# A change to a kernel

A Trainium2 kernel in raw Bass. Each change is traced through the code before it is run; then its result is given, and at the end why.

## The inputs

From the reference program:

~~~python
kernel_name = 'mk_macaron_d1_jaxref_r4_fb0402'
_drawn_inputs = setup_inputs
def setup_inputs(seed: int=0):
    np.random.seed(seed)
    _w = jnp.asarray
    def _L0_attn_setup():
        import jax, jax.numpy as jnp
        import numpy as np
        DIM_EMB = 256
        NUM_HEADS = 16
        DIM_HEAD = DIM_EMB // NUM_HEADS
        key = jax.random.key(seed)
        k1, k2, k3 = jax.random.split(key, 3)
        x = jax.random.normal(k1, (4, 512, DIM_EMB), dtype=jnp.float32)
        w_qkv = jax.random.normal(k2, (3 * NUM_HEADS * DIM_HEAD, DIM_EMB), dtype=jnp.float32) * DIM_EMB ** (-0.5)
        w_out = jax.random.normal(k3, (DIM_EMB, NUM_HEADS * DIM_HEAD), dtype=jnp.float32) * (NUM_HEADS * DIM_HEAD) ** (-0.5)
        return {'x': x, 'w_qkv': w_qkv, 'w_out': w_out}
    _L0_attn_in = _L0_attn_setup()
    def _L0_ffn_setup():
        import jax, jax.numpy as jnp
        import numpy as np
        BLOCK = 16
        _GRID = jnp.array([0.0, 0.5, 1.0, 1.5, 2.0, 3.0, 4.0, 6.0], dtype=jnp.float32)
        _MID = jnp.array([0.25, 0.75, 1.25, 1.75, 2.5, 3.5, 5.0], dtype=jnp.float32)
        def fp4_quant_dequant(x):
            shape = x.shape
            xb = x.reshape(shape[:-1] + (shape[-1] // BLOCK, BLOCK))
            scale = jnp.max(jnp.abs(xb), axis=-1, keepdims=True) / 6.0
            scale = jnp.maximum(scale, jnp.float32(1e-12))
            xn = xb / scale
            idx = jnp.searchsorted(_MID, jnp.abs(xn))
            q = _GRID[idx] * jnp.sign(xn) * scale
            return q.reshape(shape)
        def fp4_linear(x, w):
            xq = fp4_quant_dequant(x)
            wq = fp4_quant_dequant(w)
            return jnp.einsum('bsk,nk->bsn', xq, wq)
        key = jax.random.key(seed)
        k1, k2, k3, k4 = jax.random.split(key, 4)
        H, I = (256, 704)
        x = jax.random.normal(k1, (4, 1024, H), dtype=jnp.float32)
        w_gate = jax.random.normal(k2, (I, H), dtype=jnp.float32) * 0.02
        w_up = jax.random.normal(k3, (I, H), dtype=jnp.float32) * 0.02
        w_down = jax.random.normal(k4, (H, I), dtype=jnp.float32) * 0.02
        return {'x': x, 'w_gate': w_gate, 'w_up': w_up, 'w_down': w_down}
    _L0_ffn_in = _L0_ffn_setup()
    _d = {'L0_attn_x': _L0_attn_in['x'], 'L0_attn_w_qkv': _L0_attn_in['w_qkv'], 'L0_attn_w_out': _L0_attn_in['w_out'], 'L0_ffn_w_gate': _L0_ffn_in['w_gate'], 'L0_ffn_w_up': _L0_ffn_in['w_up'], 'L0_ffn_w_down': _L0_ffn_in['w_down']}
    _x0 = _d['L0_attn_x']
    _d['L0_attn_x'] = jax.random.normal(jax.random.fold_in(jax.random.key(seed), 1), (4, 2048, 256), dtype=_x0.dtype)
    del _x0
    return _d
def setup_inputs(seed=0):
    import zlib
    import numpy as np
    out = dict(_drawn_inputs(seed))
    spreads = {}
    factors = {}
    for name, (base, spread) in spreads.items():
        noise = np.random.default_rng([zlib.crc32(name.encode()), seed]).standard_normal(out[name].shape)
        drawn = base * np.exp(spread * noise) if base else spread * noise
        out[name] = jnp.asarray(drawn.astype(out[name].dtype))
    for name, factor in factors.items():
        out[name] = (out[name] * factor).astype(out[name].dtype)
    return out
~~~

## The kernel

This version passes the check below. Parts that the changes do not touch are left out, as marked.

~~~python
from contextlib import ExitStack
import numpy as np
import concourse.bass as bass
from concourse import mybir
ALU = mybir.AluOpType
ACT = mybir.ActivationFunctionType
AX = mybir.AxisListType
F32 = mybir.dt.float32
F16 = mybir.dt.float16
I32 = mybir.dt.int32
P = 128
D = 256
I = 704
H = 16
DH = 16
B, S = 4, 2048
KT = S // P
NT = B * KT
# ... lines 19 to 23 left out
HALF_ROWS = I - EVEN * P
EPS = 1e-5
CHUNK = 4
# ... lines 27 to 34 left out
def spread(scale, width):
    return scale.unsqueeze(2).broadcast_to([P, width // BLK, BLK])
def staged(eng, step, n, back, ahead, unroll=2):
    lo = -(-(back + 2) // unroll) * unroll
    hi = lo + (n - ahead - lo) // unroll * unroll
    for i in range(-ahead, lo):
        step(i, i % unroll, lambda k, i=i: 0 <= i + k < n)
    with eng.Fori(lo, hi - unroll + 1, unroll) as i:
        for u in range(unroll):
            step(i + u, u, lambda k: True)
    for i in range(hi, n + back):
        step(i, i % unroll, lambda k, i=i: 0 <= i + k < n)
def batches(eng, body):
    body(0)
    with eng.Fori(1, B) as b:
        body(b)
PARTS = 2
PAIRS = 3 * DH
NEG = 3
ROWS = NEG + PAIRS
MAX_ROW = 64
LOADS = 4
# ... lines 57 to 59 left out
GROUP = P // DH
OUT_MOVES = 8
def load_head(sp, m, Q, K, n, row, loaded, lo=0, hi=LOADS):
    q, k = (m.qk_parts[s].rearrange("a (g d) t -> a g d t", d=DH) for s in range(2))
    moves = ((Q, 0, 2, q[0:1, n].broadcast_to([2, DH, S])), (K, 0, 2, k[0:2, n]), (Q, 2, 1, q[1:2, n]), (K, 2, 1, k[0:1, n]))
    for to, at, times, ap in moves[lo:hi]:
        sp.dma_start(to[row + at * DH:row + (at + times) * DH, :], ap).then_inc(loaded, 16)
class Memory:
    def group(self, n):
        return self.first_group[:] if n == 0 else self.va[:, (n - 1) * S:n * S]
def store_head(sp, m, g):
    n, h = g // GROUP, g % GROUP
    rows = m.group(n)
    for c in range(4):
        sp.dma_start(rows[h * DH:(h + 1) * DH, c * 512:(c + 1) * 512], m.OT[32 * c:32 * c + DH, :]).then_inc(m.out_moved, 16)
        sp.dma_start(m.denom[h * DH + 4 * c:h * DH + 4 * (c + 1), :],
                     m.OT[32 * c + DH:32 * c + DH + 1, :].rearrange("o (j q) -> o j q", q=P)).then_inc(m.out_moved, 16)
def spread_denominators(sp, m, n):
    sp.wait_ge(m.denom_inverted, n + 1)
    sp.dma_start(m.denom_home.rearrange("h (p q) -> (h p) q", q=P), m.denom[:]).then_inc(m.denom_stored, 16)
    sp.wait_ge(m.denom_stored, 16 * (n + 1))
    if n > 0:
        sp.wait_ge(m.out_scaled, 4 * n)
    for h in range(GROUP):
        sp.dma_start(m.factor[h * DH:(h + 1) * DH, :], m.denom_home[h:h + 1, :].broadcast_to([DH, S])).then_inc(m.factor_loaded, 16)
# ... lines 85 to 96 stand in the diff
    with ExitStack() as ctx:
        def sb(name, shape, dt=F32):
            return ctx.enter_context(nc.sbuf_tensor(name, shape, dt))
        def sem(name):
            return ctx.enter_context(nc.semaphore(name))
        gu = sb("w_raw", [P, W1])[:]
        gu3 = gu.rearrange("p (r d) -> p r d", d=D)
        qkv_raw = sb("qkv_raw", [P, 6, D])
        out_raw = sb("out_raw", [P, KD, D])
        scaled = m.va[:, 0:W1]
        rounder = m.va[:, W1:2 * W1]
        NB = W1 // BLK
        W0 = I // P * D
        amax, scale, inv = (sb(n, [P, NB]) for n in ("w_amax", "w_scale", "w_inv"))
        ps = ctx.enter_context(nc.psum_tensor("w_ps", [P, 8, 512], F32))
        gate_loaded, up_loaded, proj_loaded = (sem(n) for n in ("gate_w_loaded", "up_w_loaded", "proj_w_loaded"))
        half = I - (I // P) * P
        full = I // P
        ident_zero, ident_ready = sem("ident_zero"), sem("ident_ready")
        dve_step = sem("w_dve_step")
        gu_quantised = sem("gate_up_quantised")
        turned, kept = sem("w_turned"), sem("w_kept")
        jobs = []
        for k in range(KD):
            for r in range(0, 6, 4):
                n = min(4, 6 - r)
                jobs.append(([qkv_raw[:, r + j, k * P:(k + 1) * P] for j in range(n)],
                             m.w_qkvT[:, k, r * P:(r + n) * P], P))
            jobs.append(([out_raw[:, j, k * P:(k + 1) * P] for j in range(KD)], m.w_outT[:, k, :], P))
        first_quantised = len(jobs)
        for k in range(KD):
            for r in range(0, GU, 4):
                n = min(4, GU - r)
                jobs.append(([gu3[:, r + j, k * P:(k + 1) * P] for j in range(n)],
                             m.w_guT[:, k, r * P:(r + n) * P], P))
        with nc.Block() as block:
            @block.sync
            def _(sp):
                def load_x(n):
                    lo, hi, loaded = m.x_pieces[n]
                    b = lo // KT
                    sp.dma_start(m.x[:, lo:hi, :], x[b].rearrange("(p k) d -> p k d", k=KT)[:, lo - b * KT:hi - b * KT, :]).then_inc(loaded, 16)
                sp.dma_start(gu3[:, 0:full, :], w_gate[0:full * P, :].rearrange("(r p) d -> p r d", p=P)).then_inc(gate_loaded, 16)
                load_x(0)
                sp.dma_start(gu3[0:half, full, :], w_gate[full * P:I, :]).then_inc(up_loaded, 16)
                sp.dma_start(gu3[half:P, full, :], w_up[0:half, :]).then_inc(up_loaded, 16)
                sp.dma_start(gu3[:, full + 1:GU, :], w_up[half:I, :].rearrange("(r p) d -> p r d", p=P)).then_inc(up_loaded, 16)
# ... lines 144 to 149 left out
            def _(pool):
# ... lines 151 to 157 left out
            def _(pe):
                pe.wait_ge(ident_ready, 2)
                pe.wait_ge(proj_loaded, 32)
                for j, (pieces, _, rows) in enumerate(jobs):
# ... lines 162 to 165 left out
                    for k, piece in enumerate(pieces):
                        last = nc.tensor.transpose(ps[0:rows, j % 8, k * P:(k + 1) * P], piece, m.ident[:])
                    last.then_inc(turned, 1)
            @block.scalar
            def _(act):
                for j, (pieces, to, rows) in enumerate(jobs):
# ... lines 172 to 174 left out
                    nc.scalar.copy(to, ps[0:rows, j % 8, 0:len(pieces) * P]).then_inc(kept, 1)
                norm.roots(act, 1, FIRST, KT)
            @block.vector
            def _(dve):
# ... lines 179 to 185 left out
                def quantise(lo, hi, quantised):
                    at = slice(lo // BLK, hi // BLK)
                    r, s, M = gu[:, lo:hi], scaled[:, lo:hi], rounder[:, lo:hi]
                    nc.vector.tensor_scalar(scale[:, at], amax[:, at], 1.0 / 6.0, TINY, ALU.mult, ALU.max).then_inc(dve_step, 1)
# ... lines 190 to 197 left out
                    nc.vector.tensor_tensor(blocks_of(r), blocks_of(s), spread(scale[:, at], hi - lo), ALU.mult).then_inc(quantised, 1)
                dve.wait_ge(gate_loaded, 16)
                largest(0, W0)
                _, _, x_loaded = m.x_pieces[0]
# ... lines 202 to 211 left out
                _, _, x_loaded = m.x_pieces[1]
# ... lines 213 to 218 left out
class FirstLead:
# ... lines 220 to 222 left out
    def __init__(self, nc, m, norm, ctx):
        self.nc, self.m = nc, m
        self.starts = {lo: loaded for lo, _, loaded in m.x_pieces[2:]}
        self.late = LateNorm(nc, m, norm, KT, 2, self.x_ready, True)
        self.dn_step, self.dn_quantised, self.dn_turned, self.dn_kept, self.half_copied = (
            ctx.enter_context(nc.semaphore(n)) for n in ("dn_w_step", "dn_quantised", "dn_w_turned", "dn_w_kept", "w_half_copied"))
        W = KD * I
        self.raw, self.scaled, self.rounder = m.dn_raw, m.va[:, 0:W], m.va[:, W:2 * W]
        self.amax, self.scale, self.inv = (m.va[:, 2 * W + k * (W // BLK):2 * W + (k + 1) * (W // BLK)] for k in range(3))
# ... lines 232 to 236 left out
    def chunks(self, job):
        return range(2 * job, min(2 * job + 2, PAIR))
    def rows(self, c):
# ... lines 240 to 262 left out
    def scalar_end(self, act, i):
        for job in range(*self.KEEPS.get(i, (0, 0))):
            act.wait_ge(self.dn_turned, job + 1)
            for k, c in enumerate(self.chunks(job)):
                rows = self.rows(c)
                self.nc.scalar.copy(self.m.w_dnT[0:rows, c, :], self.banks[job % 2][0:rows, k * D:(k + 1) * D]).then_inc(self.dn_kept, 1)
    def tensor(self, pe, step):
        step(-1)
    def turn_down(self, pe, i):
        dn3 = self.raw.rearrange("p (r i) -> p r i", i=I)
        for job in range(*self.TURNS[i]):
# ... lines 274 to 277 left out
            for k, c in enumerate(self.chunks(job)):
                rows = self.rows(c)
# ... lines 280 to 296 left out
        self.link(dve, nc.vector.tensor_reduce(self.amax, blocks_of(self.raw), AX.X, ALU.max, apply_absolute_value=True), 1)
# ... lines 298 to 326 left out
class Norm:
    VAR_STEPS, ALL_STEPS = 7, 12
    def __init__(self, nc, m, ctx, tag, home):
        self.nc, self.m = nc, m
        self.mean, self.diff, self.var, self.root, self.corr = (home[:, k * NT:(k + 1) * NT] for k in range(5))
        self.step, self.rooted, self.done, self.stats_in = (
            ctx.enter_context(nc.semaphore(f"{n}_{tag}")) for n in ("norm_step", "rooted", "normed", "stats_in"))
# ... lines 334 to 337 left out
        nc, at = self.nc, slice(lo, hi)
# ... lines 339 to 351 left out
        nc, at = self.nc, slice(lo, hi)
# ... lines 353 to 360 left out
class LateNorm:
    PER_STEP, START = 2, 2
    def __init__(self, nc, m, norm, second, counted, x_ready, first_rooted):
        self.nc, self.m, self.norm, self.x_ready = nc, m, norm, x_ready
        self.second, self.counted, self.first_rooted = second, counted, first_rooted
        middle = second + KT
        self.groups = {1: (second - (KT if second > KT else KT - FIRST), second, -1)}
        for n, lo, hi in ((2, second, middle), (3, middle, NT)):
            self.groups[n] = (lo, hi, self.START + (hi - 1 - second) // self.PER_STEP)
# ... lines 370 to 378 left out
        for n, (lo, hi, last) in self.groups.items():
# ... lines 380 to 384 left out
    def scalar(self, act, i):
        if i == -1 and not self.first_rooted:
            self.norm.roots(act, 1, *self.groups[1][0:2])
        for n in (2, 3):
            lo, hi, last = self.groups[n]
            if i == last + 1:
                self.norm.roots(act, n, lo, hi)
class NormAhead:
    LO, HI = 0, 3 * KT
    AMAX_AT, SCALES_AT = 36, 40
    def __init__(self, nc, m, norm, ctx, w_qkv, amax_home):
        self.nc, self.m, self.norm = nc, m, norm
        self.w_qkv, self.amax_home = w_qkv, amax_home
        self.raw_loaded, self.amax_ready, self.amax_stored, self.amax_spread, self.scale_step = (
            ctx.enter_context(nc.semaphore(n)) for n in ("qk_raw_loaded", "qk_amax_ready", "qk_amax_stored", "qk_amax_spread", "qk_scale_step"))
        home = m.va[:, 4 * S:5 * S]
        self.raw = home[:, 0:4 * D].rearrange("p (r d) -> p r d", d=D)
        self.spread = home[:, 4 * D:6 * D]
        small = home[:, 6 * D:]
        self.amax = small[:, 0:4]
        self.largest, self.power, self.factor = (small[:, 2 * H * k + 4:2 * H * (k + 1) + 4] for k in range(3))
# ... lines 406 to 411 left out
    def scales(self, dve, k):
# ... lines 413 to 432 left out
        if k > 6:
            c, a = (k - 7) // 2, (k - 7) % 2
            part = blocks_of(m.w_qkvT[:, c, a * D:(a + 1) * D])
# ... lines 436 to 456 left out
        last = nc.scalar.activation(m.y[:, j, :], m.x[:, t, :], ACT.Identity, bias=m.shift[:, t:t + 1], scale=m.rstd[:, t:t + 1])
    last.then_inc(m.y_ready, 1)
def ffn_phase(nc, m, tag, out, lead=None, tail=None):
    with ExitStack() as ctx:
        def sb(name, shape, dt=F32):
            return ctx.enter_context(nc.sbuf_tensor(f"{name}_{tag}", shape, dt))
        def sem(name):
            return ctx.enter_context(nc.semaphore(f"{name}_{tag}"))
        def bank(name, shape):
            return ctx.enter_context(nc.psum_tensor(f"{name}_{tag}", shape, F32))
# ... lines 467 to 495 left out
        AHEAD, TURN, DOWN, UPDATE = 4, 2, 3, 4
# ... lines 497 to 502 left out
        def half(tile, a):
            return tile[:, a * HW:(a + 1) * HW]
        def chunks(t):
# ... lines 506 to 510 left out
        with nc.Block() as block:
            @block.scalar
            def _(act):
# ... lines 514 to 560 left out
            def _(dve):
                def step(i, q, live):
                    here, z3, old = live(0), live(3), live(-UPDATE)
# ... lines 564 to 635 left out
            def _(pool):
# ... lines 637 to 658 left out
            def _(pe):
# ... lines 660 to 667 left out
                def down(t):
# ... lines 669 to 672 left out
                    for u in range(2 * odd):
                        rows = slice(u * HALF_ROWS, (u + 1) * HALF_ROWS)
# ... lines 675 to 730 left out
            def _(sp):
# ... lines 732 to 746 left out
NEG_STEPS, NEG_LOADS = 5, NEG
LEAD = 16
def head_slots(m):
    slots = m.w_ffn[:, 0:2 * S].bitcast(F16)
    Q = [slots[:, 2 * s * S:(2 * s + 1) * S] for s in range(2)]
    K = [slots[:, (2 * s + 1) * S:(2 * s + 2) * S] for s in range(2)]
# ... lines 753 to 763 left out
def load_neg_rows(sp, m, Q):
    for k in range(NEG):
        sp.dma_start(Q[k:k + 1, :].rearrange("o (t q) -> o t q", q=P),
                     m.neg_T[k * KT:(k + 1) * KT, :]).then_inc(m.neg_loaded, 16)
def store_parts(sp, m, s, i, parts):
    W, per_batch = CHUNK * P, KT // CHUNK
    b, cc = i // per_batch, i % per_batch
    for part in range(PARTS):
        rows = m.qk_parts[s, part].rearrange("(b f p) t -> b p f t", b=B, p=P)
        sp.dma_start(rows[b, :, :, cc * W:(cc + 1) * W], parts[part][:, 2 * s:2 * s + 2, :]).then_inc(m.parts_stored[i % 2], 16)
def project_phase(nc, m, norm):
# ... lines 775 to 782 left out
    Q, K = head_slots(m)
    with ExitStack() as ctx:
        def sb(name, shape, dt=F32):
            return ctx.enter_context(nc.sbuf_tensor(name, shape, dt))
        def sem(name):
            return ctx.enter_context(nc.semaphore(name))
# ... lines 789 to 791 left out
        parts = [[homes[PARTS * q + part].bitcast(F16).rearrange("p (f t) -> p f t", f=4) for part in range(PARTS)] for q in range(2)]
# ... lines 793 to 795 left out
        y_ready, y_turned, yT_kept = m.y_ready, sem("y_turned"), sem("yT_kept")
        qk_done, v_done, v_kept, high = sem("qk_done"), sem("v_done"), sem("v_kept"), sem("high_part")
# ... lines 798 to 802 left out
        duo_full, duo_used = sem("duo_full"), sem("duo_used")
        rows_set, zeros_set, neg_turned, neg_kept = sem("rows_of_ones_set"), sem("zeros_set"), sem("neg0_turned"), sem("neg0_kept")
        def duos(i):
            return range(first_duo[i], first_duo[i + 1])
        with nc.Block() as block:
            @block.scalar
            def _(act):
                def high_part(i, q):
                    if i >= 2:
                        act.wait_ge(parts_stored[q], i // 2 * (16 * STORES))
                    for n, (lo, hi) in enumerate(HALVES):
# ... lines 814 to 816 left out
                        nc.scalar.copy(parts[q][0][:, lo:hi], ps_qk[:, lo:hi]).then_inc(high, 1)
                for i in range(-1, NC):
# ... lines 819 to 823 left out
                    if 0 <= i + 1 < NC:
# ... lines 825 to 827 left out
                        nc.scalar.copy(yT[:, 1 - q], ps_T[:]).then_inc(yT_kept, 1)
# ... lines 829 to 840 left out
            def _(pe):
                M = slice(MAX_ROW, MAX_ROW + PAIRS)
                def duo(i, at):
                    if at == first_duo[i]:
                        pe.wait_ge(yT_kept, i + 2)
                    n, qt = at // (2 * KT), at % (2 * KT) // 2
                    pe.wait_ge(m.max_loaded[n], 16 * LOADS)
# ... lines 848 to 862 left out
                for i in range(-1, NC):
# ... lines 864 to 866 left out
                    if i >= 0:
# ... lines 868 to 870 left out
                        for f in range(4):
# ... lines 872 to 880 left out
                            if i == END and f == 2:
                                pe.wait_ge(m.neg_step, NEG_STEPS)
# ... lines 883 to 897 left out
            def _(dve):
# ... lines 899 to 902 left out
                norm.variance(dve, 1, 3 * KT, NT)
                def row_max(at):
                    dve.wait_ge(duo_full, at + 1)
                    nc.vector.tensor_reduce(m.mx.rearrange("p s t k -> p (s t k)")[:, at * 2:at * 2 + 2], ps_T[:],
                                            AX.X, ALU.max).then_inc(duo_used, 1)
                for i in range(NC):
# ... lines 909 to 911 left out
                    if i == END:
                        dve.wait_ge(duo_used, NDUOS)
                        nc.vector.tensor_reduce(m.neg, m.mx[:, 0], AX.X, ALU.max, negate=True).then_inc(m.neg_ready, 1)
                    for n, (lo, hi) in enumerate(HALVES):
                        dve.wait_ge(high, 2 * i + n + 1)
                        nc.vector.tensor_tensor(parts[q][1][:, lo:hi], ps_qk[:, lo:hi], parts[q][0][:, lo:hi], ALU.subtract).then_inc(low, 1)
                        if i == END and n == 0:
                            dve.wait_ge(neg_turned, 1)
                            nc.vector.tensor_copy(m.neg_T, ps_T[0:NEG * KT, 0].bitcast(F16)[:, 0:P]).then_inc(neg_kept, 1)
                    if i == ROOTS_AT:
                        norm.finish(dve, 1, 3 * KT, NT)
# ... lines 923 to 928 left out
            def _(pool):
                for s in range(2):
                    nc.gpsimd.memset(K[s][0:NEG, :], ONES).then_inc(rows_set, 1)
# ... lines 932 to 935 left out
            def _(sp):
                loads = {NC // B - 1: ((0, MAX_ROW, m.max_loaded[0], 0, LOADS),)}
                loads.update({i: ((1, MAX_ROW, m.max_loaded[1], i - 6, i - 5),) for i in range(6, 6 + LOADS)})
                loads.update({i: ((0, NEG, m.score_loaded[0], i - 10, i - 9),) for i in range(10, 10 + LOADS)})
                m.last_parts = parts[END % 2]
                for i in range(NC):
                    q, b, cc = i % 2, i // (NC // B), i % (NC // B)
                    for s in range(1 if i == END else 2):
                        sp.wait_ge(low, 2 * i + s + 1)
                        store_parts(sp, m, s, i, parts[q])
                    for n, row, loaded, lo, hi in loads.get(i, ()):
                        if n == 0 and row == MAX_ROW:
                            for u in range(2):
                                sp.wait_ge(parts_stored[u], 16 * STORES * NC // B // 2)
                        load_head(sp, m, Q[n], K[n], n, row, loaded, lo, hi)
                    if i == END - 1:
                        sp.wait_ge(neg_kept, 1)
                        load_neg_rows(sp, m, Q[0])
                sp.wait_ge(parts_stored[0], 16 * STORES * NC // 2)
def attend_phase(nc, m):
    NH = B * H
# ... lines 957 to 969 stand in the diff
        def sem(name):
            return ctx.enter_context(nc.semaphore(name))
# ... lines 972 to 1011 stand in the diff
                def neg_rows(n, s):
                    sp.wait_ge(neg_turned, n)
                    for b in range(4):
# ... lines 1015 to 1022 stand in the diff
                        if g + 1 < NH:
# ... lines 1024 to 1066 stand in the diff
                for h in range(H):
# ... lines 1068 to 1178 stand in the diff
    PER_BATCH = NG // B
    LASTG = B * H // GROUP - 1
    NORM_AFTER = PER_BATCH - 1
    STEP_AFTER = {12: -4, 15: -3, 18: -2, 23: -1}
    TURN_AFTER = 22
    def __init__(self, nc, m, norm, ctx):
        self.nc, self.m, self.norm = nc, m, norm
        self.y_done, self.x_done, self.w_loaded = (ctx.enter_context(nc.semaphore(n)) for n in ("y_done", "x2_done", "ffn_w_back"))
        self.late = LateNorm(nc, m, norm, 2 * KT, 2 * self.PER_BATCH, self.x_ready, False)
    def x_ready(self, dve, tile):
        if tile == 2 * KT:
            dve.wait_ge(self.x_done, self.NG)
    def take_banks(self, banks):
        self.banks = banks
    def bank(self, i):
        return self.banks[(i + 4) % len(self.banks)].rearrange("p (t d) -> p t d", t=self.G)
    def wait_norm(self, act, tile):
        self.late.wait_norm(act, tile)
    def wait_weights(self, pe):
# ... lines 1198 to 1209 left out
    def sync(self, sp):
        m = self.m
        store_head(sp, m, B * H - 1)
        sp.dma_start(m.w_ffn[:], m.w_ffn_home).then_inc(self.w_loaded, 16)
        spread_denominators(sp, m, self.LASTG)
    def gpsimd(self, pool, step):
        scale_group(self.nc, pool, self.m, self.LASTG)
        for i in range(-4, 0):
            step(i)
    def tensor(self, pe, step):
        nc, m = self.nc, self.m
        for i in range(self.NG):
            b = i // self.PER_BATCH
            if i == (B - 1) * self.PER_BATCH:
                pe.wait_ge(m.out_scaled, 4 * (self.LASTG + 1))
            if i >= len(self.banks):
                pe.wait_ge(self.x_done, i - len(self.banks) + 1)
            for t in range(self.G):
                tile = (i * self.G + t) % KT
                for k in range(KD):
                    last = nc.tensor.matmul(self.bank(i)[:, t, :], m.group(b * KD + k)[:, tile * P:(tile + 1) * P],
# ... lines 1231 to 1238 left out
    def vector(self, dve, step):
        nc, m, G = self.nc, self.m, self.G
        invert_denominators(nc, dve, m, self.LASTG)
        for i in range(self.NG):
            dve.wait_ge(self.y_done, i + 1)
            tiles = m.x[:, i * G:(i + 1) * G, :]
            nc.vector.tensor_tensor(tiles, self.bank(i), tiles, ALU.add).then_inc(self.x_done, 1)
# ... lines 1246 to 1256 left out
def program(nc, x, w_qkv, w_out, w_gate, w_up, w_down, out, qk_parts, w_ffn_home, denom_home, amax_home):
    with ExitStack() as ctx:
        def sb(name, shape, dt=F32):
            return ctx.enter_context(nc.sbuf_tensor(name, shape, dt))
        m = Memory()
        m.x = sb("x_res", [P, NT, D])
        m.va = sb("v_then_heads", [P, NT * D])[:]
        m.w_ffn = sb("w_ffn", [P, KD * 2 * I + PAIR * D])
# ... lines 1265 to 1275 left out
        m.max_loaded, m.score_loaded = ([ctx.enter_context(nc.semaphore(f"{n}{s}")) for s in range(2)] for n in ("max_loaded", "score_loaded"))
        m.qk_scaled = ctx.enter_context(nc.semaphore("qk_scaled"))
        m.exp_scale = sb("exp_scale", [P, H])
        m.low_part = ctx.enter_context(nc.semaphore("low_part"))
        m.parts_stored = [ctx.enter_context(nc.semaphore(f"parts_stored{q}")) for q in range(2)]
        m.neg_ready, m.neg_step, m.neg_loaded = (ctx.enter_context(nc.semaphore(n)) for n in ("neg_ready", "neg_step", "neg_loaded"))
        small = m.w_ffn[:, 2 * S:]
        m.neg_scaled, m.shrink = (small[:, 2 * P + k * KT:2 * P + (k + 1) * KT] for k in range(2))
        m.neg, m.neg_rest, m.zeros = (small[:, k * KT:(k + 1) * KT] for k in range(3))
# ... lines 1285 to 1289 left out
        m.x_pieces = [(lo, hi, ctx.enter_context(nc.semaphore(f"x_loaded{lo}"))) for lo, hi in zip(pieces, pieces[1:])]
# ... lines 1291 to 1301 left out
        m.first_group, m.factor = (sb(n, [P, S]) for n in ("first_group", "factor"))
        m.mx = m.stats[:].rearrange("p t s -> p (t s)")[:, 0:3 * 4 * KT].rearrange("p (s t k) -> p s t k", s=3, k=4)
        project_phase(nc, m, norm)
        y_and_norm.close()
        m.o_kept, m.out_moved, m.denom_inverted, m.denom_stored, m.factor_loaded, m.out_scaled = (
            ctx.enter_context(nc.semaphore(n))
# ... lines 1308 to 1311 left out
def kernel(**inputs):
# ... lines 1313 to 1316 left out
    for name in INS:
        a = np.ascontiguousarray(inputs[name])
        arrays[f"in_{name}"] = a
        args.append(nc.dram_tensor(f"in_{name}", a.shape, mybir.dt.from_np(a.dtype), kind="ExternalInput").ap())
    out = nc.dram_tensor("out", (B, S, D), F32, kind="ExternalOutput").ap()
    qk_parts = nc.dram_tensor("qk_parts_dram", (2, PARTS, B * H * DH, S), F16, kind="Internal").ap()
    w_ffn_home = nc.dram_tensor("w_ffn_dram", (P, KD * 2 * I + PAIR * D), F32, kind="Internal").ap()
    denom_home = nc.dram_tensor("denom_dram", (GROUP, S), F32, kind="Internal").ap()
    amax_home = nc.dram_tensor("qk_amax_dram", (1, 2 * D), F32, kind="Internal").ap()
# ... lines 1326 to 1328 left out
~~~

## The check

Each version is built for the chip and then run in the instruction-level simulator with its race detector on. The run must end, and the outputs must be finite and agree with the reference within bounds. A version can fail by a data race, a semaphore race, a deadlock, NaN or inf, wrong values, a read of memory that it has not written, or a refusal by the build. The simulator fills memory that was never written with NaN and refuses most reads of bytes that still belong to an earlier tile.

## Change 1, to the kernel above

~~~diff
--- before.py
+++ after.py
@@ -85,12 +85,13 @@
 def invert_denominators(nc, dve, m, n):
     dve.wait_ge(m.out_moved, (n + 1) * GROUP * OUT_MOVES * 16)
     nc.vector.reciprocal(m.denom[:], m.denom[:]).then_inc(m.denom_inverted, 1)
+def scale_part(nc, pool, m, n, c):
+    pool.wait_ge(m.factor_loaded, (n + 1) * GROUP * 16)
+    part = m.group(n)[:, c * 512:(c + 1) * 512]
+    nc.gpsimd.tensor_tensor(part, part, m.factor[:, c * 512:(c + 1) * 512], ALU.mult).then_inc(m.out_scaled, 1)
 def scale_group(nc, pool, m, n):
-    rows = m.group(n)
-    pool.wait_ge(m.factor_loaded, (n + 1) * GROUP * 16)
     for c in range(4):
-        part = rows[:, c * 512:(c + 1) * 512]
-        nc.gpsimd.tensor_tensor(part, part, m.factor[:, c * 512:(c + 1) * 512], ALU.mult).then_inc(m.out_scaled, 1)
+        scale_part(nc, pool, m, n, c)
 def weights_phase(nc, m, x, w_qkv, w_out, w_gate, w_up, w_down, norm):
     GU = 2 * I // P
     W1 = GU * D
@@ -957,13 +958,39 @@
     SLOTS = 3
     UNITS = 64
     HALF = S // 2
-    STRIP = P
     RING = 3
-    FILLS = UNITS
-    MAX_AT = 11
-    TURN_AT = 12
-    INVERT_AT = 6
-    ORDER = ((True, 0), (False, 0), (True, 1), (False, 1), (False, 2), (True, 2), (False, 3), (True, 3))
+    STRIP = 32
+    PROBS = 6
+    LAG = 2
+    PAIRS_OF_TILES = KT // 2
+    NEG_AT, TURN_AT = (6, 3), (7, 0)
+    INVERT_AT = 3
+    KEEP_AT = 3
+    EVICT_AT = 2
+    EVICTED = 2
+    HALVINGS = (256, 128)
+    TREE_STEPS = 3 * len(HALVINGS)
+    REDUCE_AT = 3
+    FIRST_ORDER = "SuSuSMSlMMlESuuSMllMSMSM"
+    ORDER = "SuSMuSSMlMlESuSMSuSMlMlM"
+    def order_of(p):
+        return FIRST_ORDER if p == 0 else ORDER
+    plan, reducers = [], [0, 0]
+    order_of_units = []
+    for g in range(NH):
+        for p in range(PAIRS_OF_TILES):
+            row = []
+            for i, kind in enumerate(c for c in order_of(p) if c in "ME"):
+                k = LEAD + 8 * p + i
+                head, k = (g + 1, k) if k < UNITS else (g + 2, k - UNITS)
+                if head < NH:
+                    evicted = int(kind == "E")
+                    row.append((i, len(order_of_units), head, k, reducers[evicted], evicted))
+                    order_of_units.append((reducers[evicted], evicted))
+                    reducers[evicted] += 1
+            plan.append(row)
+    def units_of(g, p):
+        return plan[g * PAIRS_OF_TILES + p]
     with ExitStack() as ctx:
         def sb(name, shape, dt=F32):
             return ctx.enter_context(nc.sbuf_tensor(name, shape, dt))
@@ -972,40 +999,24 @@
         Q, K = head_slots(m)
         M = slice(MAX_ROW, MAX_ROW + PAIRS)
         V = [m.w_qkvT[:].rearrange("p k f -> p (k f)").rearrange("p (s t c) -> p s t c", s=SLOTS, c=32)[:, s] for s in range(SLOTS)]
-        probs = sb("probs", [P, 4, HALF])
+        probs = sb("probs", [P, PROBS, HALF])
+        evictions = [m.w_ffn[:, 2 * S + 512 * (e + 1):2 * S + 512 * (e + 2)] for e in range(EVICTED)]
         mx = m.mx
         ps_s = ctx.enter_context(nc.psum_tensor("ps_s", [P, 2, HALF], F32))
         ps_o = ctx.enter_context(nc.psum_tensor("ps_o", [P, 512], F32))
         ps_b = ctx.enter_context(nc.psum_tensor("ps_b", [P, RING, 512], F32))
         max_loaded, score_loaded = m.max_loaded, m.score_loaded
         v_ready = sem("v_ready")
-        bank_full, bank_free = sem("bank_full"), sem("bank_free")
+        bank_full, bank_reduced, bank_evicted = sem("bank_full"), sem("bank_reduced"), sem("bank_evicted")
+        tree_step, evicted_reduced = sem("tree_step"), sem("evicted_reduced")
         neg_ready, neg_step, neg_loaded = m.neg_ready, m.neg_step, m.neg_loaded
         neg_turned = sem("neg_turned")
         FIRST_LOADS, ROW_LOADS = 16 * NEG_LOADS, 16 * 8
         HEAD_LOADS = 16 * LOADS
         scored, exped, pv_done = sem("scored"), sem("exped"), sem("pv_done")
         o_kept = m.o_kept
-        def heads(eng, body, tail):
-            for g in range(NH):
-                body(g, g % SLOTS)
-            tail()
-        FILLS_AHEAD = 0
-        def fills_before(g):
-            if not isinstance(g, int) or g < NH - 1:
-                return g * FILLS + FILLS_AHEAD
-            return g * FILLS + FILLS_AHEAD - LEAD
-        class Ring:
-            def __init__(self, start, phase):
-                self.n, self.bank = start, phase % RING
-            def next(self):
-                at = self.n, self.bank
-                self.n, self.bank = self.n + 1, (self.bank + 1) % RING
-                return at
-        def ring_of(g):
-            return Ring(fills_before(g), fills_before(g))
-        def known(g, at_least):
-            return not isinstance(g, int) or g >= at_least
+        def units_before(head, evicted):
+            return sum(1 for row in plan for _, _, h, _, _, e in row if h <= head and e == evicted)
         with nc.Block() as block:
             @block.sync
             def _(sp):
@@ -1015,8 +1026,14 @@
                         for k, count in ((0, 2), (2, 1)):
                             to = Q[s][k:k + count, :].rearrange("k (t b r) -> k b t r", b=4, r=32)
                             sp.dma_start(to[:, b], m.neg_turned[32 * b:32 * b + count * KT, 16 * k:16 * k + 32]).then_inc(neg_loaded, 16)
-                def body(g, s):
-                    if known(g, 1):
+                chunks = NT // CHUNK
+                sp.wait_ge(m.low_part, 2 * chunks)
+                store_parts(sp, m, 1, chunks - 1, m.last_parts)
+                load_head(sp, m, Q[1], K[1], 1, NEG, score_loaded[1])
+                sp.wait_ge(neg_ready, 1)
+                load_head(sp, m, Q[0], K[0], 2, MAX_ROW, max_loaded[0])
+                for g in range(NH):
+                    if g >= 1:
                         sp.wait_ge(scored, g * 2 * KT)
                         if g + 2 < NH:
                             load_head(sp, m, Q[g % 2], K[g % 2], g + 2, MAX_ROW, max_loaded[g % 2])
@@ -1024,43 +1041,55 @@
                             load_head(sp, m, Q[(g + 1) % 2], K[(g + 1) % 2], g + 1, NEG, score_loaded[(g + 1) % 2])
                     if g == 1:
                         sp.wait_ge(m.parts_stored[1], 16 * 2 * PARTS * NT // CHUNK // 2)
-                    if known(g, 1):
+                    if g >= 1:
                         sp.wait_ge(o_kept, g)
                         store_head(sp, m, g - 1)
-                    if known(g, 1) and g % GROUP == 0:
+                    if g >= 1 and g % GROUP == 0:
                         spread_denominators(sp, m, g // GROUP - 1)
-                    if not isinstance(g, int) or g + 1 < NH:
+                    if g + 1 < NH:
                         neg_rows(g + 1, (g + 1) % 2)
-                chunks = NT // CHUNK
-                sp.wait_ge(m.low_part, 2 * chunks)
-                store_parts(sp, m, 1, chunks - 1, m.last_parts)
-                load_head(sp, m, Q[1], K[1], 1, NEG, score_loaded[1])
-                sp.wait_ge(neg_ready, 1)
-                load_head(sp, m, Q[0], K[0], 2, MAX_ROW, max_loaded[0])
-                heads(sp, body, lambda: None)
             @block.gpsimd
             def _(pool):
-                def keep(n, s):
+                def keep(n):
+                    s = n % SLOTS
                     nc.gpsimd.tensor_copy(V[s][:, :, 0:DH], m.va.rearrange("p (g k d) -> p g k d", k=KT, d=DH)[:, n]).then_inc(v_ready, 1)
                 def minus_max(n):
-                    if known(n, 2):
+                    if n >= 2:
                         pool.wait_ge(neg_turned, n - 1)
                     split_minus_max(nc, pool, m, n)
-                def body(g, s):
-                    if known(g, 1) and (not isinstance(g, int) or g + 2 < NH):
-                        pool.wait_ge(pv_done, g * KT)
-                        keep(g + 2, (s + 2) % SLOTS)
-                    if g > 1 and g % GROUP == 1:
-                        scale_group(nc, pool, m, g // GROUP - 1)
-                    if not isinstance(g, int) or g + 1 < NH:
-                        pool.wait_ge(neg_step, (g + 1) * NEG_STEPS)
-                        minus_max(g + 1)
+                def tree(e):
+                    at = evictions[e % EVICTED]
+                    pool.wait_ge(bank_evicted, e + 1)
+                    for n, width in enumerate(HALVINGS):
+                        one, other = at[:, 0:width], at[:, width:2 * width]
+                        step = e * TREE_STEPS + 3 * n
+                        nc.gpsimd.tensor_tensor(one, one, other, ALU.subtract).then_inc(tree_step, 1)
+                        pool.wait_ge(tree_step, step + 1)
+                        nc.gpsimd.tensor_scalar(one, one, 0.0, None, ALU.max).then_inc(tree_step, 1)
+                        pool.wait_ge(tree_step, step + 2)
+                        nc.gpsimd.tensor_tensor(one, one, other, ALU.add).then_inc(tree_step, 1)
+                        if width > HALVINGS[-1]:
+                            pool.wait_ge(tree_step, step + 3)
+                def trees(g, p):
+                    for _, _, _, _, e, evicted in units_of(g, p):
+                        if evicted:
+                            tree(e)
                 for s in range(SLOTS):
                     nc.gpsimd.memset(V[s][:, :, DH:DH + 1], 1.0)
                     nc.gpsimd.memset(V[s][:, :, DH + 1:], 0.0)
-                    keep(s, s)
+                    keep(s)
                     pool.wait_ge(v_ready, s + 1)
-                heads(pool, body, lambda: None)
+                for g in range(NH):
+                    for p in range(PAIRS_OF_TILES):
+                        if p == NEG_AT[0] and g + 1 < NH:
+                            pool.wait_ge(neg_step, (g + 1) * NEG_STEPS)
+                            minus_max(g + 1)
+                        trees(g, p)
+                        if p == 0 and g >= 1 and g + 2 < NH:
+                            pool.wait_ge(pv_done, g * KT)
+                            keep(g + 2)
+                        if g > 1 and g % GROUP == 1 and 1 <= p <= 4:
+                            scale_part(nc, pool, m, g // GROUP - 1, p - 1)
             @block.scalar
             def _(act):
                 head_scale = [nc.scalar.alloc_register(f"exp_scale{h}") for h in range(H)]
@@ -1068,111 +1097,139 @@
                     nc.scalar.reg_load(head_scale[h], m.exp_scale[0:1, h:h + 1].bitcast(I32))
                 def keep_o(g):
                     act.wait_ge(pv_done, g * KT)
-                    if known(g, 2):
+                    if g >= 2:
                         act.wait_ge(m.out_moved, (g - 1) * OUT_MOVES * 16)
                     nc.scalar.copy(m.OT[:], ps_o[:]).then_inc(o_kept, 1)
-                def body(g, s):
-                    for kt in range(KT):
-                        for half in range(2):
-                            act.wait_ge(scored, g * 2 * KT + 2 * kt + half + 1)
-                            if known(g, 1) or kt >= 2:
-                                act.wait_ge(pv_done, g * KT + kt - 1)
-                            nc.scalar.activation(probs[:, (2 * kt + half) % 4, :], ps_s[:, half, :], ACT.Exp,
+                def evict(n, e):
+                    act.wait_ge(bank_full, n + 1)
+                    if e >= EVICTED:
+                        act.wait_ge(evicted_reduced, e - EVICTED + 1)
+                    nc.scalar.copy(evictions[e % EVICTED], ps_b[:, n % RING, :]).then_inc(bank_evicted, 1)
+                for g in range(NH):
+                    for p in range(PAIRS_OF_TILES):
+                        for j in range(4):
+                            if j == EVICT_AT:
+                                for _, n, _, _, e, evicted in units_of(g, p):
+                                    if evicted:
+                                        evict(n, e)
+                            if p == 0 and j == KEEP_AT and g >= 1:
+                                keep_o(g)
+                            at = g * KT + 2 * p + j // 2
+                            act.wait_ge(scored, 2 * at + j % 2 + 1)
+                            if at >= PROBS // 2:
+                                act.wait_ge(pv_done, at - PROBS // 2 + 1)
+                            nc.scalar.activation(probs[:, (2 * at + j % 2) % PROBS, :], ps_s[:, j % 2, :], ACT.Exp,
                                                  scale=head_scale[g % H]).then_inc(exped, 1)
-                        if kt == 0 and known(g, 1):
-                            keep_o(g)
-                heads(act, body, lambda: keep_o(NH))
+                keep_o(NH)
             @block.vector
             def _(dve):
-                def unit(ring, s, k):
-                    n, bank = ring.next()
+                def unit(n, head, k):
                     dve.wait_ge(bank_full, n + 1)
-                    nc.vector.tensor_reduce(mx[:, s, k // 4, bass.ds(k % 4, 1)], ps_b[:, bank, :], AX.X, ALU.max).then_inc(bank_free, 1)
-                def minus_max(ring, n, s):
-                    dve.wait_ge(bank_free, ring.n)
+                    nc.vector.tensor_reduce(mx[:, head % SLOTS, k // 4, k % 4:k % 4 + 1], ps_b[:, n % RING, :], AX.X, ALU.max).then_inc(bank_reduced, 1)
+                def reduce_evicted(g, p):
+                    for _, _, head, k, e, evicted in units_of(g, p):
+                        if evicted:
+                            dve.wait_ge(tree_step, (e + 1) * TREE_STEPS)
+                            nc.vector.tensor_reduce(mx[:, head % SLOTS, k // 4, k % 4:k % 4 + 1], evictions[e % EVICTED][:, 0:HALVINGS[-1]],
+                                                    AX.X, ALU.max).then_inc(evicted_reduced, 1)
+                def minus_max(n):
+                    dve.wait_ge(bank_reduced, units_before(n, 0))
+                    if units_before(n, 1):
+                        dve.wait_ge(evicted_reduced, units_before(n, 1))
                     dve.wait_ge(neg_step, n * NEG_STEPS)
-                    nc.vector.tensor_reduce(m.neg, mx[:, s], AX.X, ALU.max, negate=True).then_inc(neg_ready, 1)
+                    nc.vector.tensor_reduce(m.neg, mx[:, n % SLOTS], AX.X, ALU.max, negate=True).then_inc(neg_ready, 1)
                 def turn_neg(n):
                     dve.wait_ge(neg_step, (n + 1) * NEG_STEPS)
-                    if known(n, 2):
+                    if n >= 2:
                         dve.wait_ge(neg_loaded, FIRST_LOADS + (n - 1) * ROW_LOADS)
                     nc.vector.transpose(m.neg_turned, m.neg_padded[:, 0:P // 2]).then_inc(neg_turned, 1)
-                def body(g, s):
-                    ring = ring_of(g)
-                    more, more2 = (not isinstance(g, int) or g + d < NH for d in (1, 2))
-                    for kt in range(KT):
-                        for j in range(4):
-                            k = LEAD + 4 * kt + j
-                            if k < UNITS and more:
-                                unit(ring, (s + 1) % SLOTS, k)
-                            if k >= UNITS and more2:
-                                unit(ring, (s + 2) % SLOTS, k - UNITS)
-                            if kt == TURN_AT and j == 1 and more:
+                for g in range(NH):
+                    for p in range(PAIRS_OF_TILES):
+                        if p == INVERT_AT and g >= 1 and g % GROUP == 0:
+                            invert_denominators(nc, dve, m, g // GROUP - 1)
+                        here = {i: unit_at for i, *unit_at in units_of(g, p)}
+                        for i in range(8):
+                            if i in here:
+                                n, head, k, _, evicted = here[i]
+                                if not evicted:
+                                    unit(n, head, k)
+                            if i == REDUCE_AT and (g, p) > (0, 0):
+                                reduce_evicted(*((g, p - 1) if p > 0 else (g - 1, PAIRS_OF_TILES - 1)))
+                            if (p, i) == NEG_AT and g + 1 < NH:
+                                minus_max(g + 1)
+                            if (p, i) == TURN_AT and g + 1 < NH:
                                 turn_neg(g + 1)
-                        if kt == INVERT_AT and known(g, 1) and g % GROUP == 0:
-                            invert_denominators(nc, dve, m, g // GROUP - 1)
-                        if kt == MAX_AT and more:
-                            minus_max(ring, g + 1, (s + 1) % SLOTS)
-                heads(dve, body, lambda: None)
             @block.tensor
             def _(pe):
-                def take(ring):
-                    n, bank = ring.next()
-                    if not isinstance(n, int) or n >= RING:
-                        pe.wait_ge(bank_free, n - RING + 1)
-                    return bank
-                def unit(ring, n, k):
-                    s = n % 2
-                    if k == (0 if known(n, 2) else LEAD):
-                        pe.wait_ge(max_loaded[s], HEAD_LOADS * (n // 2 + 1))
+                def unit(n, head, k):
+                    s = head % 2
+                    if k == (LEAD if head == 1 else 0):
+                        pe.wait_ge(max_loaded[s], HEAD_LOADS * (head // 2 + 1))
+                    if n >= RING:
+                        place, evicted = order_of_units[n - RING]
+                        pe.wait_ge(bank_evicted if evicted else bank_reduced, place + 1)
                     qt, kb = k // 4, k % 4
-                    bank = take(ring)
                     for j in range(0, P, STRIP):
-                        last = nc.tensor.matmul(ps_b[j:j + STRIP, bank, :], Q[s][M, qt * P + j:qt * P + j + STRIP],
+                        last = nc.tensor.matmul(ps_b[j:j + STRIP, n % RING, :], Q[s][M, qt * P + j:qt * P + j + STRIP],
                                                 K[s][M, kb * 512:(kb + 1) * 512], start=True, stop=True)
                     last.then_inc(bank_full, 1)
-                def values(g, s, kt):
-                    pe.wait_ge(exped, g * 2 * KT + 2 * kt + 2)
-                    if kt == 0:
-                        pe.wait_ge(v_ready, g + 1)
-                        if known(g, 1):
-                            pe.wait_ge(o_kept, g)
+                def score(g, kt, c):
+                    slot, half, at = g % 2, c // 2, g * KT + kt
+                    if kt == 0 and c == 0:
+                        pe.wait_ge(score_loaded[slot], HEAD_LOADS * (g // 2 + 1))
+                        pe.wait_ge(neg_loaded, FIRST_LOADS + g * ROW_LOADS)
+                    if c % 2 == 0 and at >= 1:
+                        pe.wait_ge(exped, 2 * at + half - 1)
+                    for j in range(0, P, STRIP):
+                        last = nc.tensor.matmul(ps_s[j:j + STRIP, half, (c % 2) * 512:(c % 2 + 1) * 512],
+                                                K[slot][0:ROWS, kt * P + j:kt * P + j + STRIP],
+                                                Q[slot][0:ROWS, c * 512:(c + 1) * 512], start=True, stop=True)
+                    if c % 2:
+                        last.then_inc(scored, 1)
+                def values_ready(at):
+                    pe.wait_ge(exped, 2 * at + 2)
+                    if at % KT == 0:
+                        pe.wait_ge(v_ready, at // KT + 1)
+                        pe.wait_ge(o_kept, at // KT)
+                def product(at, c, rows, lo, hi, start, stop):
+                    return nc.tensor.matmul(ps_o[32 * c:32 * c + 32, lo:hi], V[at // KT % SLOTS][rows, at % KT, :],
+                                            probs[rows, (2 * at + c // 2) % PROBS, c % 2 * 512 + lo:c % 2 * 512 + hi], start=start, stop=stop)
+                def values_part(at, part):
+                    upper, a = part < 2, part % 2
+                    if part == 0:
+                        values_ready(at)
+                    rows = slice(P // 2, P) if upper else slice(0, P // 2)
                     for c in range(4):
-                        last = nc.tensor.matmul(ps_o[32 * c:32 * c + 32, :], V[s][:, kt, :],
-                                                probs[:, (2 * kt + c // 2) % 4, (c % 2) * 512:(c % 2 + 1) * 512],
-                                                start=(kt == 0), stop=(kt == KT - 1))
+                        last = product(at, c, rows, 256 * a, 256 * (a + 1), at % KT == 0 and part == 0, at % KT == KT - 1 and part == 3)
+                    if part == 3:
+                        last.then_inc(pv_done, 1)
+                def values(at):
+                    values_ready(at)
+                    for c in range(4):
+                        last = product(at, c, slice(0, P), 0, 512, at % KT == 0, at % KT == KT - 1)
                     last.then_inc(pv_done, 1)
-                def body(g, s):
-                    ring = ring_of(g)
-                    more, more2 = (not isinstance(g, int) or g + d < NH for d in (1, 2))
-                    slot = g % 2
-                    pe.wait_ge(score_loaded[slot], HEAD_LOADS * (g // 2 + 1))
-                    pe.wait_ge(neg_loaded, FIRST_LOADS + g * ROW_LOADS)
-                    for kt in range(KT):
-                        for maxima, c in ORDER:
-                            if maxima:
-                                k = LEAD + 4 * kt + c
-                                if k < UNITS and more:
-                                    unit(ring, g + 1, k)
-                                if k >= UNITS and more2:
-                                    unit(ring, g + 2, k - UNITS)
-                                continue
-                            half = c // 2
-                            if c % 2 == 0 and (known(g, 1) or kt >= 1):
-                                pe.wait_ge(exped, g * 2 * KT + 2 * kt + half - 1)
-                            for j in range(0, P, STRIP):
-                                last = nc.tensor.matmul(ps_s[j:j + STRIP, half, (c % 2) * 512:(c % 2 + 1) * 512],
-                                                        K[slot][0:ROWS, kt * P + j:kt * P + j + STRIP],
-                                                        Q[slot][0:ROWS, c * 512:(c + 1) * 512], start=True, stop=True)
-                            if c % 2:
-                                last.then_inc(scored, 1)
-                        if kt > 0:
-                            values(g, s, kt - 1)
-                        elif known(g, 1):
-                            values(g - 1, (s + 2) % SLOTS, KT - 1)
-                def tail():
-                    values(NH - 1, (NH - 1) % SLOTS, KT - 1)
-                heads(pe, body, tail)
+                for g in range(NH):
+                    for p in range(PAIRS_OF_TILES):
+                        here = {i: unit_at for i, *unit_at in units_of(g, p)}
+                        scores = units = parts = 0
+                        for token in order_of(p):
+                            if token == "S":
+                                score(g, 2 * p + scores // 4, scores % 4)
+                                scores += 1
+                            elif token in "ME":
+                                if units in here:
+                                    n, head, k, _, _ = here[units]
+                                    unit(n, head, k)
+                                units += 1
+                            else:
+                                at = g * KT + 2 * p - LAG + parts // 4
+                                if at >= 0 and here:
+                                    values_part(at, parts % 4)
+                                elif at >= 0 and parts % 4 == 3:
+                                    values(at)
+                                parts += 1
+                for at in range(NH * KT - LAG, NH * KT):
+                    values(at)
 class Merge:
     G = 2
     NG = NT // G
~~~

### Trace

1. Hunks in order.
- `scale_part` is split out of `scale_group`: `m.group(n)`, `m.factor`, `factor_loaded`, `out_scaled`.
- `attend_phase` constants: STRIP 128→32, PROBS 6, token strings, and a static `plan` of units.
- `probs` grows from 4 to 6 halves; two `evictions` appear in `m.w_ffn`; `bank_free` becomes `bank_reduced`/`bank_evicted`; `tree_step` and `evicted_reduced` are new.
- sync: the preamble is inlined before the loop.
- gpsimd: halving trees are added; keep, minus_max and scaling move.
- scalar: one eviction per pair; probs waits change.
- vector: the evicted strip is reduced one pair later.
- tensor: token order, half-row value products, LAG 2.

2. Token counts. Both strings hold 8 S, 8 M/E and 8 u/l, with E as unit 3. At g=0, p=0, k=16..23 for head 1; at p=5, k=56..63; at p=6, k=64 becomes head 2, k=0. At g=62, p=6 gives head 64, which is dropped. So a pair has eight units or none. Head 1 units 0..15 come from the earlier phase (`LEAD = 16`). The counts agree.

3. Do bank waits match the reducers? `order_of_units` stores (place, evicted); PE waits `place + 1` on `bank_evicted` or `bank_reduced` for unit n-3. At g=0: units 0,1,2 get reduced places 0,1,2; unit 3 gets evicted place 0; unit 4 gets reduced place 3. Unit 6 reuses bank 0 and waits `bank_evicted >= 1`. VectorE reduces in i order, ScalarE evicts in p order, so each semaphore has one incrementing engine. No bank collision on ps_b: each bank has one reader between two PE writes.

4. Eviction buffers. Evict e waits `evicted_reduced >= e-1`, which is the reduction of e-2, the prior user of that slot. That reduction waited `tree_step >= (e-1)*6`. Inside a tree every operation waits for the one before; 3 operations × 2 widths = 6. The last add carries no wait, but the next tree works on the other buffer and VectorE waits for the full count. The arithmetic b + max(a-b, 0) is the maximum up to rounding. As a softmax shift, used for numerator and denominator alike, a rounded value does no harm. GpSimd touches SBUF only, and ScalarE does the PSUM read.

5. Where do evictions lie? Columns 2S+512..2S+1536 = 4608..5632 of `w_ffn`, whose width is 2816+256·PAIR. PAIR = 2I/P = 11 gives 5632, an exact fit; PAIR's definition is left out. The printed small tensors end at column 288 past 2S; the homes of `neg_padded` and `neg_turned` are left out. The slots Q, K end at 4096. `last_parts` is still read early in this phase, its home left out; the `parts_stored[1]` wait at g == 1 just ahead of `store_head(…, 0)` suggests homes in `first_group`/`factor`. No clash is shown.

6. SBUF in bytes: x 65536, va 65536, w_ffn 22528, w_qkvT 6144, w_outT 2048, first_group and factor 16384, probs 24576, OT 2048, stats about 1536, identity, denom, rstd, shift and exp_scale about 1600. That is about 207936 against about 208 KiB. Around 5 KB remain for small tensors left out, the norm home (1280) among them. It fits on printed evidence. PSUM: 4+1+3 = 8 banks.

7. Value products. Part 0 (rows 64..127, columns 0..255) has start for at%16 == 0; part 1 writes columns 256..511 without it. Would part 1 add to the prior head? The Trainium skill's PSUM page says a first_mm clears the bits of the whole bank over the written quadrants, so part 1 overwrites. Each c has its own quadrant, so c=1 does not clear c=0. Parts 2 and 3 add rows 0..63. On the chip, no stop on columns 0..255 matters not: last_mm has no effect there.

8. Do u (row tile 64) and l (row tile 0) collide in ps_o? That page warns that different row tiles may not write one bank at once. Between the last u and first l, ORDER has `SSM` and FIRST_ORDER has `SMS` or `SM`. M uses rows 64..111 and, with STRIP 32, all four column tiles, so it queues behind u on each; l starts after M in program order. From l back to u there is always an S (rows 0..50, four columns): `lES` inside, and `lM` then `S` across pairs. Here units are all present; pairs without units use full-row `values`. The separation holds everywhere.

9. probs and ps_s. Exp of tile at waits `pv_done >= at-2`, so tile at-3, which shares slot (2at)%6, is finished. PE waits `exped >= 2at+half-1` before rewriting a half. Tile 0 needs nothing.

10. Deadlock at p=0, g≥1. ScalarE at j=2 evicts (PE token 11), then at j=3 keeps o after `pv_done >= 16g`. PE finishes the parts at token 18; before that its S tokens are four of kt 0 and two of kt 1, needing at most the first exp of kt 0. E needs unit 0 reduced, which VectorE does before its i=3 wait. Exp of tile 2p+1 needs tile 2p-2, whose parts end at token 10. No cycle.

11. GpSimd and VectorE. At p=6 GpSimd waits for `neg_ready` before trees(6); VectorE at (6,3) needs only trees(5), then does minus_max. `units_before(1)` is 42 reduced and 6 evicted, all reached. turn_neg at (7,0) needs GpSimd's split, which precedes trees(6). trees(6) is awaited at (7,3). This closes.

12. Keep, stores, scaling. keep(g+2) overwrites slot (g-1)%3 after `pv_done >= 16g`, and PE waits `v_ready`. At g=8 VectorE waits `out_moved` at p=3; sync has issued store_head(7) after o_kept 8, from p=0. Scaling at g=9, p 1..4, waits factor_loaded 128; sync issues those loads in its g=8 pass. The next group's spread waits out_scaled 4. Sync's order is unchanged. At the end, reduction for g=62, p=5 runs at p=6, and `keep_o(NH)` needs store_head(62), issued at g=63.

13. No fault was found. The riskiest new access is the two-row-tile accumulation in ps_o; the M tokens between u and l with `STRIP = 32`, and part 0's whole-bank clear, close it. Residual doubt is SBUF room and the left-out homes. The forecast is that the version passes.

Verdict before the run: it passes the check (chance of passing: 82 in 100).

### Result

The version failed with a data race.

~~~text
PsumBankConflict: PSUM bank conflict (core 0): PE WRITE(ps_o) and the earlier PE WRITE(ps_o) both use PSUM bank 4, partitions 0-31, and nothing orders them: the earlier instruction is PE instruction #1982 and engine PE is only synchronized with PE instructions through #1961. PSUM collision: two Tensor Engine matmuls from different row tiles (stationary operands at SBUF partitions 64 and 0, tiling mode 64x32) write the same PSUM bank quadrant (partitions 0-31 and 0-31) without ordering. The PE array runs different row tiles of one tiling mode concurrently; on trn2 this is NRT error 1004 (PSUM_COLLISION) at 4 or more fp32 columns per matmul and silently wrong sums at 1-2 columns.
Prior Instruction I-33015 :  PE Matmult out=[dt.float32@ps_o_set+256:[[512, 32], [1, 256]]] in=[dt.float32@probs_set+393472:[[6144, 64], [1, 256]], dt.float32@w_qkvT_set+98304:[[1536, 64], [1, 32]]] start_tensor_calc=False stop_tensor_calc=False tile_size=(64, 32) tile_position=(64, 0) 
Current Instruction I-33033 :  PE Matmult out=[dt.float32@ps_o_set:[[512, 32], [1, 256]]] in=[dt.float32@probs_set:[[6144, 64], [1, 256]], dt.float32@w_qkvT_set:[[1536, 64], [1, 32]]] start_tensor_calc=False stop_tensor_calc=False tile_size=(64, 32) tile_position=(0, 0) 
~~~

## Trying a fix

The prior write (`ps_o` columns from 256, `tile_position=(64, 0)`) is part 1 of a value product. The current write, at `(0, 0)` in partitions 0-31, is its part 2. `probs` slot 0 and V tile 0 fit `at = 0`, emitted at g=0, p=1, where `ORDER` puts `SSM` between second `u` and first `l`. Step 8 takes that M as a fence, but queue order behind it orders no completion across row tiles. PE's own sync reaches #1961, while the prior write is #1982. Splitting one bank's accumulation over two row tiles set it off. A repair that leaves both row tiles writing `ps_o` needs completion waits or explicit drains both ways: part 1 to part 2, and part 3 to the next part 0, which `exped` covers only through product at-3. Waiting at each switch keeps the token order and half-row products.

~~~diff
--- before.py
+++ after.py
@@ -1015,4 +1015,5 @@
         HEAD_LOADS = 16 * LOADS
         scored, exped, pv_done = sem("scored"), sem("exped"), sem("pv_done")
+        upper_done, uppers = sem("upper_done"), []
         o_kept = m.o_kept
         def units_before(head, evicted):
@@ -1189,4 +1190,5 @@
                 def values_ready(at):
                     pe.wait_ge(exped, 2 * at + 2)
+                    pe.wait_ge(pv_done, at)
                     if at % KT == 0:
                         pe.wait_ge(v_ready, at // KT + 1)
@@ -1199,7 +1201,12 @@
                     if part == 0:
                         values_ready(at)
+                    if part == 2:
+                        pe.wait_ge(upper_done, len(uppers))
                     rows = slice(P // 2, P) if upper else slice(0, P // 2)
                     for c in range(4):
                         last = product(at, c, rows, 256 * a, 256 * (a + 1), at % KT == 0 and part == 0, at % KT == KT - 1 and part == 3)
+                    if part == 1:
+                        uppers.append(at)
+                        last.then_inc(upper_done, 1)
                     if part == 3:
                         last.then_inc(pv_done, 1)
~~~

Part 2 now starts after part 1 has completed, and each product starts after `pv_done` counts the one before it, so both row-tile switches in `ps_o` are ordered. Each awaited increment stands earlier in PE's own program, so no cycle arises, and `uppers` counts only split products. One semaphore is added and no memory. The run stopped early in the attention phase, so later evictions, trees and left-out buffer homes remain unproved; they are the main risk. Chance of passing: 77 in 100.

The patched version passed the check.

The pass confirms that semaphore waits at the row-tile switches in `ps_o` satisfy the check; it does not test either wait alone, and the patched version was not run on a chip. It cures the fault, giving up any overlap across those switches. `values_ready` also orders consecutive full-row products, more than this fault needs. "only through product at-3" is false: a preceding S wait reaches at-2. "orders no completion" overstates: the page gives in-order completion.

## Why change 1 failed

The rule is in the Trainium skill's PSUM page: different row tiles may not write one bank at once, and software must synchronize them; disjoint columns of the bank do not help. Before the change, each product's matmul covered all 128 partitions per c, so `ps_o` had no row-tile switch.

The page's in-order matmul starts and completions leave actual overlap across the fifteen matmuls between the two named ones (three of part 1, eight of S, four of M) unsettled.

The trace in hindsight. Step 8 found the right place, cited the right rule and then closed it wrongly: "it queues behind u on each; l starts after M in program order". It took queue order and a few intervening matmuls for ordering, without looking for a semaphore.

Listing PE's waits between `values_part(at, 1)` and `values_part(at, 2)` would have shown the gap. `values_ready` runs only for part 0, the S wait reaches back to the pair before, and the unit wait reaches three units back. None covers part 1.

Step 8 also gives `SSM` as ORDER's only separation; its second u-to-l gap is `SM`. "From l back to u there is always an S" is true, but that S is no synchronization either: in `lES` and the u after it, PE waits only on `exped` values and on a unit that do not depend on that l. So "The separation holds everywhere" is false there too, and the patched version needs its `pv_done` wait as well as `upper_done`. Step 13 rested the pass on this same argument.

To carry over. When two matmuls of one tiling mode on different row tiles write one PSUM bank and quadrant, whether they accumulate or not and whichever columns they write, look for a semaphore wait or an explicit drain that covers the earlier matmul; intervening matmuls in the TensorE queue are not that synchronization.
